# Splitting the accumulation of mixed-tile weight products into M between VectorE and a ScalarE-copy plus GpSimd-add path

A Trainium2 kernel in raw Bass, reviewed for correctness before it was run.

## The reference

~~~python
import numpy as np
import jax
import jax.numpy as jnp
def _softmax(x, axis=-1):
    return jax.nn.softmax(x, axis=axis)
def _gelu(x):
    return jax.nn.gelu(x, approximate=True)
def _silu(x):
    return jax.nn.silu(x)
def _sigmoid(x):
    return jax.nn.sigmoid(x)
def _layernorm(x, axis=-1, eps=1e-05):
    m = jnp.mean(x, axis=axis, keepdims=True)
    v = jnp.var(x, axis=axis, keepdims=True)
    return (x - m) / jnp.sqrt(v + eps)
def _scatter_add(tgt, idx, src, axis=0):
    return tgt.at[idx].add(src)
def _segment_sum(src, seg, n):
    return jax.ops.segment_sum(src, seg, n)
kernel_name = 'mk_gnn_preln_d2_gnn_r8_896af3'
def setup_inputs(seed: int=0):
    np.random.seed(seed)
    _w = jnp.asarray
    def _rec_inputs():
        import jax
        import jax.numpy as jnp
        _gk = jax.random.key(seed)
        x = -8.776e-05 + 1 * jax.random.normal(jax.random.fold_in(_gk, 1), (1250, 512), jnp.float32)
        _s = jax.random.randint(jax.random.fold_in(_gk, 2), (20000,), 0, 1250, jnp.int32)
        _d = jax.random.randint(jax.random.fold_in(_gk, 3), (20000,), 0, 1250, jnp.int32)
        _loop = jnp.arange(1250, dtype=jnp.int32)
        src = jnp.concatenate([_s, _d, _loop])
        dst = jnp.concatenate([_d, _s, _loop])
        _o = jnp.argsort(dst, stable=True)
        src = src[_o]
        dst = dst[_o]
        edge_weight = jax.random.uniform(jax.random.fold_in(_gk, 13), (41250,), jnp.float32, 0.0, 0.999998)
        return (x, src, dst, edge_weight)
    x, src, dst, edge_weight = _rec_inputs()
    def _L0_gnn_setup():
        import jax, jax.numpy as jnp
        import numpy as np
        N_NODES = 1250
        N_EDGES = 20000
        D_FEAT = 512
        OUT_CH = 512
        key = jax.random.key(seed)
        k1, k2, k3, k4 = jax.random.split(key, 4)
        x = jax.random.normal(k1, (N_NODES, D_FEAT), dtype=jnp.float32)
        edge_index = jax.random.randint(k2, (N_EDGES, 2), 0, N_NODES, dtype=jnp.int64)
        W = jax.random.normal(k3, (OUT_CH, 2 * D_FEAT), dtype=jnp.float32) / np.sqrt(2 * D_FEAT)
        b = jax.random.normal(k4, (OUT_CH,), dtype=jnp.float32) * 0.01
        return {'x': x, 'edge_index': edge_index, 'num_local_nodes': N_NODES, 'W': W, 'b': b}
    _L0_gnn_all = _L0_gnn_setup()
    _L0_gnn_in = {k: v for k, v in _L0_gnn_all.items() if k in ('W', 'b')}
    del _L0_gnn_all
    def _L1_gnn_setup():
        import jax, jax.numpy as jnp
        import numpy as np
        N_NODES = 12500
        N_EDGES = 50000
        IN_FT = 512
        OUT_FT = 512
        key = jax.random.key(seed)
        k_feat, k_ei, k_ew, k_w, k_a = jax.random.split(key, 5)
        feat = jax.random.normal(k_feat, (N_NODES, IN_FT), dtype=jnp.float32)
        edge_index = jax.random.randint(k_ei, (2, N_EDGES), 0, N_NODES, dtype=jnp.int64)
        edge_weight = jax.random.uniform(k_ew, (N_EDGES,), dtype=jnp.float32)
        bound = float(np.sqrt(6.0 / (IN_FT + OUT_FT)))
        W = jax.random.uniform(k_w, (OUT_FT, IN_FT), dtype=jnp.float32, minval=-bound, maxval=bound)
        alpha = jnp.array(0.25, dtype=jnp.float32)
        return {'feat': feat, 'edge_index': edge_index, 'edge_weight': edge_weight, 'num_nodes': N_NODES, 'W': W, 'alpha': alpha}
    _L1_gnn_all = _L1_gnn_setup()
    _L1_gnn_in = {k: v for k, v in _L1_gnn_all.items() if k in ('W', 'alpha')}
    del _L1_gnn_all
    return {'x': x, 'src': src, 'dst': dst, 'edge_weight': edge_weight, 'L0_gnn_W': _L0_gnn_in['W'], 'L0_gnn_b': _L0_gnn_in['b'], 'L1_gnn_W': _L1_gnn_in['W'], 'L1_gnn_alpha': _L1_gnn_in['alpha']}
def reference(x, src, dst, edge_weight, L0_gnn_W, L0_gnn_b, L1_gnn_W, L1_gnn_alpha):
    import jax
    import jax.numpy as jnp
    def _L0_gnn_ref(x, edge_index, num_local_nodes, W, b):
        import jax, jax.numpy as jnp
        import numpy as np
        N_NODES = 1250
        N_EDGES = 20000
        D_FEAT = 512
        OUT_CH = 512
        src = edge_index[:, 0]
        tgt = edge_index[:, 1]
        x_i = x[src]
        x_j = x[tgt]
        x_ij = jnp.concatenate([x_i, x_j], axis=1)
        m_ij = jax.nn.relu(x_ij @ W.T + b)
        out = jax.ops.segment_sum(m_ij, src, num_segments=num_local_nodes)
        return out
    def _L1_gnn_ref(feat, edge_index, edge_weight, num_nodes, W, alpha):
        import jax, jax.numpy as jnp
        import numpy as np
        N_NODES = 12500
        N_EDGES = 50000
        IN_FT = 512
        OUT_FT = 512
        h = jnp.einsum('ni,oi->no', feat, W)
        row, col = (edge_index[0], edge_index[1])
        msgs = h[row] * edge_weight[:, None]
        out = jax.ops.segment_sum(msgs, col, num_segments=num_nodes)
        return jnp.where(out >= 0, out, alpha * out)
    edge_index = jnp.stack([src, dst])
    edge_index_t = jnp.stack([src, dst], axis=1)
    h = jnp.maximum(_layernorm(x, axis=-1), 0.0)
    x = x + _L0_gnn_ref(h, edge_index_t, 1250, L0_gnn_W, L0_gnn_b)
    h = jnp.maximum(_layernorm(x, axis=-1), 0.0)
    x = x + _L1_gnn_ref(h, edge_index, edge_weight, 1250, L1_gnn_W, L1_gnn_alpha)
    return x
_drawn_inputs = setup_inputs
def setup_inputs(seed=0):
    import zlib
    import numpy as np
    out = dict(_drawn_inputs(seed))
    spreads = {}
    factors = {'L0_gnn_b': 3.811}
    for name, (base, spread) in spreads.items():
        noise = np.random.default_rng([zlib.crc32(name.encode()), seed]).standard_normal(out[name].shape)
        drawn = base * np.exp(spread * noise) if base else spread * noise
        out[name] = jnp.asarray(drawn.astype(out[name].dtype))
    for name, factor in factors.items():
        out[name] = (out[name] * factor).astype(out[name].dtype)
    return out
~~~

## The kernel before

This version passed the check below.

Parts that the change does not touch are left out, as marked.

~~~python
from contextlib import ExitStack
import concourse.bass as bass
from concourse import mybir
ALU = mybir.AluOpType
ACT = mybir.ActivationFunctionType
AX = mybir.AxisListType
F32 = mybir.dt.float32
F32R = mybir.dt.float32r
BF16 = mybir.dt.bfloat16
F16 = mybir.dt.float16
I32 = mybir.dt.int32
U16 = mybir.dt.uint16
P = 128
N = 1250
D = 512
E = 41250
BN = 125
NBLK = N // BN
NBKT = NBLK * NBLK
EROWS = 125
ECOLS = E // EROWS
TILE = 128
GRP = 4
SPREADS = 2
PAIR = 2
NBP = NBLK // 2
NMIX = NBLK * NBP
MGRP = -(-NMIX // GRP)
MIXC = MGRP * GRP
NGRP = -(-(E // TILE + NBLK * (PAIR - 1)) // GRP)
PURE = NGRP * GRP
NT = MIXC + PURE
AGRP = MGRP + NGRP
UPPER = 65536.0
MID_TILE = MIXC + PURE // 2
MID_SLOT = 24576.0
TABLE_FIELDS = 2
FIELDS = 4
W_AT, CODE_AT = 0, 1
PIECES = 3
PIECE_AT = 1
RING = 6
CHUNK = 66
NCHUNK = ECOLS // CHUNK
PICK = 7
NPICK = -(-NBKT // PICK)
HCOLS = 11
KINDS = ["AADADADADAVDADAADADADAADADADVADAD" * 2] * (NCHUNK - 1) + ["DAADVADADAV" * 6]
PE_COLS = [(k, c) for k in range(NCHUNK) for c in range(CHUNK) if KINDS[k][c] != "D"]
DMA_COLS = [(k, c) for k in range(NCHUNK) for c in range(CHUNK) if KINDS[k][c] == "D"]
FIRST = [sum(at < k for at, _ in PE_COLS) for k in range(NCHUNK + 1)]
ACT_BEFORE = [sum(KINDS[k][c] == "A" for k, c in PE_COLS[:q]) for q in range(len(PE_COLS))]
DVE_BEFORE = [sum(KINDS[k][c] == "V" for k, c in PE_COLS[:q]) for q in range(len(PE_COLS))]
BATCH = 14
BATCHES_OF = [range(k * BATCH, len(DMA_COLS), 2 * BATCH) for k in range(2)]
SENT = [sum(min(BATCH, len(DMA_COLS) - n) for n in BATCHES_OF[k]) for k in range(2)]
SPLIT = (slice(0, 112), slice(112, BN))
X_PARTS = (slice(0, 2), slice(2, NBLK))
BASES_AT, PREFIX_AT, PICK_AT, SLOTS_AT = 4, 9, 14, 30
COUNT_BACK, COPY_BACK = 7, 1
STEP = 16
NORMAL_AT, TURN_AT, ROUND_AT, REST_AT, PRODUCT_AT = 2, 5, 8, 12, 13
HI_AT, LOW_AT, LO_AT = (19, 23), (23, 26), (27, 29)
UNROLL = 4
TURNS = (NGRP - 4) // UNROLL
REST = 2 + TURNS * UNROLL
KC = D // P
OHW = BN + 1
MAGIC = 12582912.0
EPS = 1e-5
SHIFT_S = 64
IN_RANGE = "the offsets come from counts of started blocks and buckets, 1 to 10 or 100 by construction"
assert EROWS * ECOLS == E and NCHUNK * CHUNK == ECOLS and ECOLS % HCOLS == 0 and CHUNK % 2 == 0
assert 2 * NCHUNK == NBLK and UNROLL % 2 == 0 and GRP % 2 == 0 and NT * TILE <= 2 * MID_SLOT < UPPER
def build(nc, x, src, dst, edge_weight, w0, b0, w1, alpha, out):
    rows_dram = nc.dram_tensor("edge_rows", [2, AGRP, GRP * P], BF16).ap()
    table_dram = nc.dram_tensor("edge_table", [1 + P * NT, TABLE_FIELDS], F32).ap()
    with ExitStack() as top:
        def sb(name, shape, dt, scope=top, side="left"):
            return scope.enter_context(nc.sbuf_tensor(name, shape, dt, side=side))
        def sem(name):
            return top.enter_context(nc.semaphore(name))
        S = sb("S", [P, NBLK, D], F32)
# ... lines 84 to 105 left out
        with ExitStack() as early:
# ... lines 107 to 122 left out
            slot_base = early_sb("slot_base", [EROWS, NBKT], F32)
            both = early_sb("both", [EROWS, NMIX], F32)
            own_mix = early_sb("own_mix", [NBLK, NBLK, NBP], F32)
            mix_at = early_sb("mix_at", [NBLK, NBP], F32)
# ... lines 127 to 138 left out
        with ExitStack() as scope:
# ... lines 140 to 156 left out
            with ExitStack() as back:
                raw = sb1("raw", [P, NT, TABLE_FIELDS], F32, back)
                code = sb1("code", [P, NT], F32, back)
                spare = sb1("spare", [P, NT], F32, back)
                started = sb1("started", [NBKT, PURE], F32, back)
                odd = sb1("odd", [P, MIXC], F32, back)
                spare_d = sb1("spare_d", [P, NT], F32, back)
# ... lines 164 to 187 left out
            psum = scope.enter_context(nc.psum_tensor("psum1", [P, 8, 512], F32))
# ... lines 189 to 193 left out
            HALF = CHUNK // 2
            count_ps = psum[0:NBLK, 4:6, 0:HALF * NBLK]
            turn_ps = psum[:, 2, 0:KC * BN].rearrange("p (c n) -> p c n", c=KC)
            AB_BANK = (7, 6)
# ... lines 198 to 261 left out
            with nc.Block() as block:
                @block.sync
                def _(sp):
                    for rows in SPLIT:
                        sp.dma_start(src_i[rows], src.rearrange("(p c) -> p c", p=EROWS)[rows]).then_inc(src_in, 16)
                    for part, blocks in enumerate(X_PARTS):
                        for rows in SPLIT:
                            sp.dma_start(S[rows, blocks], x.rearrange("(b p) d -> p b d", p=BN)[rows, blocks]).then_inc(x_in[part], 16)
                        if part == 0:
                            sp.dma_start(w_in[:], w0.rearrange("(o p) i -> p o i", p=P)).then_inc(w_loaded, 16)
# ... lines 272 to 355 left out
                def _(dve):
# ... lines 357 to 381 left out
                    def pick(k, g):
# ... lines 383 to 385 left out
                        if g > 0:
                            dve.wait_ge(picked, n)
                        else:
                            dve.wait_ge(planes_clear, k + 1)
                        dve.copy_predicated(planes[:, 0:nb, :].rearrange("p b c -> p (b c)"),
# ... lines 391 to 410 left out
                    def column(q):
# ... lines 412 to 417 left out
                        if KINDS[k][at] == "A":
                            dve.tensor_scalar(hot_lane[r][:], iota_h[0:EROWS], lane[:, k % 2, at:at + 1], None,
                                              ALU.is_equal).then_inc(col_hot, 1)
                        else:
                            shape = [EROWS, PIECES, TILE]
                            dve.scalar_tensor_tensor(out=lane_piece[r][:], in0=iota[0:EROWS, 0:TILE].unsqueeze(1).to_broadcast(shape),
# ... lines 424 to 566 left out
                def _(pe):
# ... lines 568 to 588 left out
                    def place(q):
                        k, at = PE_COLS[q]
                        r = q % RING
                        if KINDS[k][at] == "A":
                            pe.wait_ge(act_pieces, ACT_BEFORE[q] + 1)
                        else:
                            pe.wait_ge(dve_pieces, DVE_BEFORE[q] + 1)
                        for f in range(PIECES):
                            mm = pe.matmul(code_ps if f == 0 else weight_ps, lane_piece[r][:, f, :], hot_tile[r][:],
                                           start=(q == 0 and f < 2), stop=True, skip_group_check=True)
                        mm.then_inc(placed, 1)
# ... lines 600 to 653 left out
                    for k in range(NCHUNK):
                        last = FIRST[k + 1] - FIRST[k] - 1
                        for i in range(last + 1):
# ... lines 657 to 675 left out
                            elif i == 6:
                                pe.wait_ge(started_ready, 1)
                                pe.wait_ge(table_coef, 1)
                                pe.matmul(psum[0:1, 3, 0:PURE], dst_coef, started[:], start=True, stop=True)
                                pe.matmul(psum[0:1, 4, 0:PURE], all_one, started[:], start=True, stop=True)
                                pe.matmul(psum[0:1, 5, 0:PURE // PAIR], src_start, started[:, 0:PURE:PAIR],
                                          start=True, stop=True).then_inc(tables_ps, 1)
                @block.scalar
                def _(act):
                    def copy_counts(k):
                        act.wait_ge(counted, k + 1)
                        if k > 0:
                            act.wait_ge(carried, k)
                        act.copy(counts[:, :, 1:CHUNK + 1].rearrange("s d (h c) -> s d h c", h=2),
                                 count_ps.rearrange("s h (c d) -> s d h c", d=NBLK)).then_inc(count_out, 1)
                    def pieces(q):
# ... lines 692 to 704 left out
                    def out_of_psum(b, m, part, done):
                        act.copy((a_hi, b_hi, a_lo, b_lo)[2 * part + m][:, b * D:(b + 1) * D],
                                 psum[0:BN, AB_BANK[m], :]).then_inc(done, 1)
                    for rows in SPLIT:
                        act.dma_start(dst_i[rows], dst.rearrange("(p c) -> p c", p=EROWS)[rows]).then_inc(dst_in, 16)
                    act.dma_start(weight[:], edge_weight.rearrange("(p c) -> p c", p=EROWS)).then_inc(weight_in, 16)
                    act.wait_ge(consts, 3)
                    act.copy(ident_b[:], ident[:])
                    act.copy(before_b[:], before[:]).then_inc(act_own, 1)
                    act.mul(minus_ident[:], ident[:], -1.0).then_inc(act_own, 1)
                    for v in range(NBLK):
                        act.wait_ge(digits_ready, v + 1)
                        ins = act.copy(by_group[:, :, v, :], dig_s[:, v, :].rearrange("p (g c) -> p g c", c=HCOLS))
                    ins.then_inc(grouped, 1)
                    steps = [2]
                    def step(ins):
                        steps[0] += 1
                        ins.then_inc(act_own, 1)
                        act.wait_ge(act_own, steps[0])
                    def moments(blocks):
                        for b in blocks:
                            step(act.activation(h1[:], S[0:BN, b, :], ACT.Identity, accum_out=sums[:, 0, b:b + 1]))
                        these = slice(blocks[0], blocks[-1] + 1)
                        step(act.mul(neg_mean[0:BN, these], sums[:, 0, these], -1.0 / D))
                        for b in blocks:
                            step(act.activation(h1[:], S[0:BN, b, :], ACT.Square, bias=neg_mean[0:BN, b:b + 1],
                                                accum_out=sums[:, 1, b:b + 1]))
                    def turned_weights(i):
                        act.wait_ge(w_ps, i + 1)
                        act.copy(w0T[0][:, i, :], psum[:, 6 + i % 2, :])
                        act.copy(w0T_full[i][:], psum[:, 6 + i % 2, :]).then_inc(w_full, 1)
                    act.wait_ge(act_own, 2)
                    act.wait_ge(x_in[0], 32)
# ... lines 738 to 748 left out
                    for k in range(NCHUNK):
                        for i in range(FIRST[k + 1] - FIRST[k]):
# ... lines 751 to 756 left out
                            for b in range(NBLK):
# ... lines 758 to 762 left out
                                if stage == ROUND_AT:
                                    act.wait_ge(h_ps, b + 1)
                                    act.copy(h1T[0][:, :, 0:BN], turn_ps).then_inc(hT_hi, 1)
                                for m in range(2):
                                    if stage == HI_AT[m]:
# ... lines 768 to 772 left out
                            if k == NCHUNK - 1 and i == 9:
                                act.wait_ge(tables_ps, 1)
                                act.activation(expand_at[:, :, 0:GRP], psum[0:1, 3, 0:PURE].rearrange("p (g j) -> p g j", j=GRP),
                                               ACT.Copy, bias=float((NBLK - 1) * D), scale=float(D))
                                act.activation(gather_at[:, :, 0:GRP], psum[0:1, 4, 0:PURE].rearrange("p (g j) -> p g j", j=GRP),
                                               ACT.Copy, bias=-float(BN), scale=float(BN))
                                for table in (expand_at, gather_at):
                                    act.activation(table[:, :, GRP:GRP + 2],
                                                   psum[0:1, 5, 0:PURE // PAIR].rearrange("p (g h) -> p g h", h=2),
                                                   ACT.Copy, bias=-float(D), scale=float(D))
        scope_m, scope = ExitStack(), ExitStack()
        M = sb("M", [BN, NBKT, BN], F32, scope_m)
        hot_s = [sb(f"hot_s{k}", [P, GRP, OHW], F32R, scope) for k in range(2)]
        hot_d = [sb(f"hot_d{k}", [P, 2, GRP, OHW], BF16, scope) for k in range(2)]
        hot_w = [sb(f"hot_w{h}", [P, PAIR, 2, OHW], F32R, scope) for h in range(2)]
        pair_w = [sb(f"pair_w{h}", [BN, PAIR, 2, OHW], F32, scope) for h in range(2)]
        spread = [sb(f"spread{k}", [BN, GRP * P], BF16, scope) for k in range(2)]
        with ExitStack() as rows:
# ... lines 791 to 800 left out
        edge_ps = [psum_scope.enter_context(nc.psum_tensor(f"edge_ps{k}", [P, D], F32)) for k in range(GRP)]
        node_ps = [psum_scope.enter_context(nc.psum_tensor(f"node_ps{k}", [BN, D], F32)) for k in range(2)]
        m_ps = [psum_scope.enter_context(nc.psum_tensor(f"m_ps{h}", [BN, PAIR, 2, OHW], F32)) for h in range(2)]
        m_clear = sem("m_clear")
        hots_d = sem("hots_d")
        rows_ps = sem("rows_ps")
        rows_out = sem("rows_out")
        first_spread = sem("first_spread")
        hots_w = sem("hots_w")
        rows_stored = [sem(f"rows_stored{f}") for f in range(2)]
        spread_in = [sem(f"spread_in{k}") for k in range(2 * SPREADS)]
        squared = sem("squared")
        turned = sem("turned")
        edge_ready = sem("edge_ready")
        hi_ready = sem("hi_ready")
        lo_ready = sem("lo_ready")
        tile_summed = sem("tile_summed")
        m_ready = sem("m_ready")
        m_copied = sem("m_copied")
        node_added = sem("node_added")
        m_joined = sem("m_joined")
        m_added = sem("m_added")
        mix_weighed = sem("mix_weighed")
        mix_ps = sem("mix_ps")
        mix_added = sem("mix_added")
        psum_scope.close()
        scope.close()
        scope_ab.close()
        tail = ExitStack()
        def sb3(name, shape, dt):
            return sb(name, shape, dt, tail, "right")
        G = [sb3(f"G_{part}", [BN, NBLK, D], F32R) for part in ("hi", "lo")]
        w1_in = sb3("w1_in", [P, KC, D], F32)
        w1T = [sb3(f"w1T_{part}", [P, KC, D], F32R) for part in ("hi", "lo")]
        h2 = [sb3(f"h2_{k}", [BN, D], F32) for k in range(2)]
        h2T = [[sb3(f"h2T_{part}{k}", [P, KC, BN + 1], F32R) for part in ("hi", "lo")] for k in range(2)]
        M_d = [[sb3(f"M_{part}{k}", [BN, NBLK, BN + 1], F32R) for part in ("hi", "lo")] for k in range(2)]
        result = [sb3(f"result{k}", [BN, D], F32) for k in range(2)]
        neg_part = sb3("neg_part", [BN, D], F32)
        psum = tail.enter_context(nc.psum_tensor("psum3", [P, 8, 512], F32))
        w1_loaded = sem("w1_loaded")
        stats_own = sem("stats_own")
        var_ready = sem("var_ready")
        std3 = sem("std3")
        rstd3 = sem("rstd3")
        h2_ready = sem("h2_ready")
# ... lines 847 to 861 left out
        BATCHES = ((0, 5), (5, 9), (9, NBLK))
        def blocks_of_m(d):
            return M[:].rearrange("p (s d) n -> p s d n", d=NBLK)[:, :, d, :]
        def row_of(g):
            return g + MGRP if g < NGRP else g - NGRP
        def squares_before(g):
            return 2 * g if g < NGRP else 2 * NGRP + 3 * (g - NGRP)
        def tiles_of_mix(u):
            return range(u * GRP, min((u + 1) * GRP, NMIX))
        with nc.Block() as block:
            @block.sync
            def _(sp):
# ... lines 874 to 876 left out
                for g in range(1, AGRP):
                    for f in range(2):
# ... lines 879 to 883 left out
                        if g > SPREADS:
                            had = g - SPREADS
                            sp.wait_ge(squared, squares_before(had) + (f + 1 if had < NGRP else 3 - f))
                        at = row_of(g)
                        sp.dma_start(spread[k][:], rows_dram[f, at:at + 1, :].to_broadcast([BN, GRP * P])).then_inc(spread_in[k], 16)
                sp.wait_ge(edge_ready, PURE + NMIX)
                sp.dma_start(w1_in[:], w1.rearrange("(o p) i -> p o i", p=P)).then_inc(w1_loaded, 16)
                for b in range(NBLK):
# ... lines 892 to 897 left out
            def _(pool):
# ... lines 899 to 913 left out
                def add_weights(g, h, first=False):
                    at = offsets(g, h)
                    pool.wait_ge(m_joined, g * 2 + h + 1)
                    for j in range(PAIR):
                        if first and h == 0 and j == 0:
                            pool.wait_ge(m_clear, 1)
                        else:
                            pool.wait_ge(m_added, g * GRP + h * PAIR + j)
                        part = M.rearrange("p b n -> p (b n)")[:, bass.ds(at[j], BN)]
                        pool.tensor_tensor(part, part, pair_w[h][:, j, 0, 0:BN], ALU.add).then_inc(m_added, 1)
                def group(g, k, second=False):
                    for h in range(2):
# ... lines 926 to 931 left out
                with pool.Fori(1, NGRP // 2) as it:
                    group(it * 2, 0)
                    group(it * 2 + 1, 1)
                for g in range(NGRP // 2 * 2, NGRP):
                    group(g, g % 2)
                def weigh_mixed(m):
                    u, j = divmod(m, GRP)
                    h = m % 2
                    if j == 0:
                        pool.wait_ge(hots_d, NGRP + u + 1)
                    if m < 2:
                        pool.wait_ge(m_ready, NGRP * 2 + h - 1)
                    else:
                        pool.wait_ge(mix_ps, m - 1)
                    for f, part in enumerate((weight_h[:].bitcast(F32), weight_l)):
                        pool.tensor_tensor(hot_w[h][:, f], hot_d[(NGRP + u) % 2][:, :, j, :],
                                           part[:, m:m + 1].unsqueeze(2).to_broadcast([P, 2, OHW]), ALU.mult).then_inc(mix_weighed, 1)
                for h in range(2):
                    weigh_mixed(h)
                    add_weights(NGRP - 1, h)
                for m in range(2, NMIX):
                    weigh_mixed(m)
            @block.tensor
            def _(pe):
                def sum_tile(g, j, k):
                    pe.wait_ge(lo_ready, g * GRP + j + 1)
                    sums = node_ps[j // PAIR]
                    pe.matmul(sums[:], hot_s[k][:, j, 0:BN], msg_hi[j][:], start=(j % PAIR == 0), stop=False)
                    pe.matmul(sums[:], hot_s[k][:, j, 0:BN], msg_lo[j][:], start=False,
                              stop=(j % PAIR == PAIR - 1)).then_inc(tile_summed, 1)
                def weights(g, k, h, first=False):
                    pe.wait_ge(hots_w, g * 4 + 2 * h + 2)
                    if not first:
                        pe.wait_ge(m_copied, g * 2 + h - 1)
                    for j in range(PAIR):
                        mm = pe.matmul(m_ps[h][:, j], hot_s[k][:, h * PAIR + j, 0:BN], hot_w[h][:, j], start=True, stop=True)
                    mm.then_inc(m_ready, 1)
                def offsets(g):
                    _, at = nc.values_load_multi_w_load_instructions(
                        expand_at[0:1, bass.ds(g, 1), 0:GRP + 2].rearrange("p g j -> p (g j)"),
                        engines=[mybir.EngineType.PE], min_val=0, max_val=(NBLK - 1) * D,
                        skip_runtime_bounds_check_because=IN_RANGE)
                    return at
# ... lines 975 to 1040 left out
                    pe.matmul(ps, turned_s[k][:, at], a_lo[:, source], start=False, stop=False)
                    if j == 0:
                        pe.wait_ge(turned, n + 3)
                    pe.matmul(ps, turned_o[:, at], b_hi[:, second], start=False, stop=False)
                    pe.matmul(ps, turned_o[:, at], b_lo[:, second], start=False, stop=True).then_inc(edge_ready, 1)
                def sum_mixed(m):
                    u, j = divmod(m, GRP)
                    s, p = divmod(m, NBP)
                    k = (NGRP + u) % 2
                    pe.wait_ge(lo_ready, PURE + m + 1)
                    pe.matmul(node_ps[s % 2][:], hot_s[k][:, j, 0:BN], msg_hi[j][:], start=p == 0, stop=False)
                    pe.matmul(node_ps[s % 2][:], hot_s[k][:, j, 0:BN], msg_lo[j][:], start=False,
                              stop=p == NBP - 1).then_inc(tile_summed, 1)
                def weights_mixed(m):
                    u, j = divmod(m, GRP)
                    h, k = m % 2, (NGRP + u) % 2
                    pe.wait_ge(mix_weighed, 2 * m + 2)
                    if m < 2:
                        pe.wait_ge(m_copied, NGRP * 2 - 1 + h)
                    else:
                        pe.wait_ge(mix_added, m - 1)
                    for f in range(2):
                        mm = pe.matmul(m_ps[h][:, 0], hot_s[k][:, j, 0:BN], hot_w[h][:, f], start=f == 0, stop=f == 1)
                    mm.then_inc(mix_ps, 1)
                for m in range(NMIX):
                    edges_mixed(m)
                    if m < 2:
                        sum_tile(NGRP - 1, PAIR + m, (NGRP - 1) % 2)
                    else:
                        sum_mixed(m - 2)
                    if m in (1, 3):
                        weights(NGRP - 1, (NGRP - 1) % 2, m // 2)
                    if m >= GRP:
                        weights_mixed(m - GRP)
                for m in range(NMIX - 2, NMIX):
                    sum_mixed(m)
                def product(ps, stationary, moving, first, last):
                    pe.matmul(ps, stationary[0], moving[0], start=first, stop=False)
                    pe.matmul(ps, stationary[1], moving[0], start=False, stop=False)
                    return pe.matmul(ps, stationary[0], moving[1], start=False, stop=last)
                def turn_h(b):
# ... lines 1082 to 1087 left out
                    mm.then_inc(h2_ps, 1)
                def turn_w1(i):
                    for o in range(KC):
                        mm = pe.transpose(psum[:, i, o * P:(o + 1) * P], w1_in[:, o, i * P:(i + 1) * P], ident[:])
                    mm.then_inc(w1_ps, 1)
                weights_mixed(NMIX - 4)
                turn_h(0)
                weights_mixed(NMIX - 3)
                pe.wait_ge(node_added, NGRP * 2 + NBLK)
                turn_h(1)
                weights_mixed(NMIX - 2)
                weights_mixed(NMIX - 1)
                pe.wait_ge(w1_loaded, 16)
                for i in range(KC):
                    turn_w1(i)
                for b in range(NBLK):
                    if b >= 1 and b + 1 < NBLK:
                        turn_h(b + 1)
                    pe.wait_ge(h2_lo, b + 1)
                    if b < 2:
                        pe.wait_ge(mix_added, NMIX - 1 + b)
                    else:
                        pe.wait_ge(g_lo, b - 1)
                    for c in range(KC):
                        if b == 0:
                            pe.wait_ge(w1_lo, c + 1)
                        mm = product(psum[0:BN, 6 + b % 2, :], [part[:, c, 0:BN] for part in h2T[b % 2]],
                                     [part[:, c, :] for part in w1T], c == 0, c == KC - 1)
                    mm.then_inc(g_ps, 1)
                for d in range(NBLK):
                    pe.wait_ge(m_lo, d + 1)
                    if d >= 8:
                        pe.wait_ge(out_step, 2 * (d - 8) + 2)
                    for s in range(NBLK):
                        if d == 0:
                            pe.wait_ge(g_lo, s + 1)
                        mm = product(psum[0:BN, d % 8, :], [part[:, s, 0:BN] for part in M_d[d % 2]],
                                     [part[:, s, :] for part in G], s == 0, s == NBLK - 1)
                    mm.then_inc(out_ps, 1)
            @block.scalar
            def _(act):
# ... lines 1129 to 1137 left out
                def copy_weights(g, h, first=False):
                    act.wait_ge(m_ready, g * 2 + h + 1)
                    if not first:
                        act.wait_ge(m_added, g * GRP + h * PAIR - PAIR)
                    act.copy(pair_w[h][:], m_ps[h][:]).then_inc(m_copied, 1)
                def group(g, k, turn, start=None, last=False):
                    for j in range(GRP):
# ... lines 1145 to 1161 left out
                def next_mixed(v, j):
# ... lines 1163 to 1166 left out
                        one_hot_of(n + j, made[j - 1])
                    if j < 3:
                        act.wait_ge(turned, n + j)
                        f = j % 2
                        act.wait_ge(spread_in[pair + f], turn * 16 + 16)
                        act.activation(square[:], spread[pair + f][:], ACT.Square, bias=minus_no[0:BN, :],
                                       scale=-1.0 if j == 2 else 1.0).then_inc(squared, 1)
                def mixed(u):
                    for m in tiles_of_mix(u):
                        j = m % GRP
                        act.wait_ge(edge_ready, PURE + m + 1)
                        act.activation(msg_hi[j][:], edge_ps[j][:], ACT.Relu).then_inc(hi_ready, 1)
                        if m == 0:
                            copy_weights(NGRP - 2, 1)
                        if m == 2:
                            copy_weights(NGRP - 1, 0)
                        if m == 4:
                            copy_weights(NGRP - 1, 1)
                        if u + 1 < MGRP:
                            next_mixed(u + 1, j)
                for f, row in enumerate((row_d, row_s)):
                    act.wait_ge(rows_ps, f + 1)
                    act.copy(row[:], edge_ps[f][0:AGRP, :]).then_inc(rows_out, 1)
                first_square(0)
                one_hot_of(1, turned_d[0])
                act.wait_ge(turned, 1)
                first_square(1)
                one_hot_of(2, turned_s[0])
                for g in range(UNROLL + 2):
                    group(g, g % 2, g // 2, start=g)
                with act.Fori(1, TURNS) as it:
                    for i in range(UNROLL):
                        group(it * UNROLL + 2 + i, i % 2, it * (UNROLL // 2) + (2 + i) // 2)
                for g in range(REST, NGRP):
                    group(g, g % 2, g // 2, last=g == NGRP - 1)
                def deviation(b):
                    lo, hi = BATCHES[b]
                    act.wait_ge(var_ready, hi)
                    act.activation(std[:, lo:hi], mv[:, lo:hi, 1], ACT.Sqrt, bias=eps_t[0:BN, :]).then_inc(std3, 1)
                def normal(b):
                    act.activation(h2[b % 2][:], S[0:BN, b, :], ACT.Relu, bias=shift[0:BN, b:b + 1],
                                   scale=rstd[0:BN, b:b + 1]).then_inc(h2_ready, 1)
                def high_of_m(d):
                    act.copy(M_d[d % 2][0][:, :, 0:BN], blocks_of_m(d)).then_inc(m_hi, 1)
                def high_of_h2(b):
                    act.wait_ge(h2_ps, b + 1)
                    act.copy(h2T[b % 2][0][:, :, 0:BN],
                             psum[:, 4 + b % 2, 0:KC * BN].rearrange("p (c n) -> p c n", c=KC)).then_inc(h2_hi, 1)
                def high_of_w1(i):
                    act.wait_ge(w1_ps, i + 1)
                    act.copy(w1T[0][:, i, :], psum[:, i, :]).then_inc(w1_hi, 1)
                for u in range(MGRP):
                    mixed(u)
                    if u == 8:
                        deviation(0)
                act.wait_ge(rstd3, 2)
                normal(0)
                normal(1)
                deviation(1)
                high_of_h2(0)
                deviation(2)
                high_of_h2(1)
                for i in range(KC):
                    high_of_w1(i)
                for b in range(NBLK):
                    if b >= 2:
                        act.wait_ge(g_ps, b - 1)
                        high_of_h2(b)
                    if b == 3:
                        act.wait_ge(rstd3, 4)
                    if b == 7:
                        act.wait_ge(rstd3, 6)
                    if b + 2 < NBLK:
                        normal(b + 2)
                    if b >= 1:
                        act.wait_ge(g_ps, b)
                        act.copy(G[0][:, b - 1, :], psum[0:BN, 6 + (b - 1) % 2, :]).then_inc(g_hi, 1)
                act.wait_ge(mix_added, NMIX)
                high_of_m(0)
                act.wait_ge(g_ps, NBLK)
                act.copy(G[0][:, NBLK - 1, :], psum[0:BN, 6 + (NBLK - 1) % 2, :]).then_inc(g_hi, 1)
                high_of_m(1)
                for d in range(2, NBLK):
                    act.wait_ge(out_ps, d - 1)
                    high_of_m(d)
            @block.vector
            def _(dve):
                def rows_of(g, h):
                    _, at = nc.values_load_multi_w_load_instructions(
                        gather_at[0:1, bass.ds(g, 1), GRP + h:GRP + h + 1].rearrange("p g j -> p (g j)"),
                        engines=[mybir.EngineType.DVE], min_val=0, max_val=(NBLK - 1) * D,
                        skip_runtime_bounds_check_because=IN_RANGE)
                    return bass.ds(at[0], D)
                def add_sums(g, h, first=False):
                    rows_at = rows_of(g, h)
                    dve.wait_ge(tile_summed, g * GRP + (h + 1) * PAIR)
                    if not first:
                        dve.wait_ge(node_added, g * 2 + h)
                    rows = S.rearrange("p b d -> p (b d)")[0:BN, rows_at]
                    dve.tensor_tensor(rows, rows, node_ps[h][:], ALU.add).then_inc(node_added, 1)
                def join_weights(g, h):
                    dve.wait_ge(m_copied, g * 2 + h + 1)
                    dve.tensor_tensor(pair_w[h][:, :, 0, :], pair_w[h][:, :, 0, :], pair_w[h][:, :, 1, :],
                                      ALU.add).then_inc(m_joined, 1)
                def make_hots(hot, local, at):
# ... lines 1272 to 1274 left out
                def group(g, k, start=None, last=False):
                    for j in range(GRP):
# ... lines 1277 to 1291 left out
                        if j == 3:
                            if last:
                                dve.wait_ge(m_ready, g * 2)
                                make_hots(hot_s[1 - k][:], local_s, 0)
                            else:
                                if start != 0:
                                    dve.wait_ge(m_ready, g * 2)
# ... lines 1299 to 1327 left out
                def low_of_w1(i):
                    dve.wait_ge(w1_hi, i + 1)
                    low_of(w1T[1][:, i, :], psum[:, i, :], w1T[0][:, i, :], w1_lo)
                def stats_of(blocks):
                    for n in blocks:
                        dve.bn_stats(stats[:, n, :], S[0:BN, n, :]).then_inc(stats_own, 1)
                def moments_of(blocks):
                    for n in blocks:
                        dve.wait_ge(stats_own, n + 1)
                        dve.bn_aggr(mv[:, n, :], stats[:, n, :]).then_inc(var_ready, 1)
                def add_mixed(m):
                    if m == 0:
                        dve.wait_ge(m_added, PURE)
                    dve.wait_ge(mix_ps, m + 1)
                    blocks = M[:, 2 * m:2 * m + 2, :]
                    dve.tensor_tensor(blocks, blocks, m_ps[m % 2][:, 0, :, 0:BN], ALU.add).then_inc(mix_added, 1)
                def add_block(s):
                    dve.wait_ge(tile_summed, PURE + (s + 1) * NBP)
                    dve.wait_ge(node_added, NGRP * 2 + s)
                    dve.tensor_tensor(S[0:BN, s, :], S[0:BN, s, :], node_ps[s % 2][:], ALU.add).then_inc(node_added, 1)
                def stats_of_block(s):
                    dve.wait_ge(node_added, NGRP * 2 + s + 1)
                    stats_of((s,))
                def mixed(u):
                    for m in tiles_of_mix(u):
                        j = m % GRP
                        dve.wait_ge(hi_ready, PURE + m + 1)
                        dve.scalar_tensor_tensor(out=msg_lo[j][:], in0=edge_ps[j][:], scalar=0.0,
                                                 in1=msg_hi[j][:].bitcast(F32), op0=ALU.max,
                                                 op1=ALU.subtract).then_inc(lo_ready, 1)
                        if m == 1:
                            add_sums(NGRP - 1, 1)
                            join_weights(NGRP - 2, 1)
                        if m == 3:
                            join_weights(NGRP - 1, 0)
                        if m == 5:
                            join_weights(NGRP - 1, 1)
                        if m >= GRP + 1:
                            add_mixed(m - GRP - 1)
                        if j == 2 and u + 1 < MGRP:
                            if u == 0:
                                dve.wait_ge(hots_w, NGRP * 4)
                            else:
                                dve.wait_ge(mix_weighed, u * 2 * GRP)
                            hots_of_mixed(u + 1)
                        if j == 3 and u + 1 < MGRP:
                            if u == 0:
                                dve.wait_ge(m_ready, NGRP * 2)
                            else:
                                dve.wait_ge(mix_ps, u * GRP)
                            make_hots(hot_s[(NGRP + u + 1) % 2][:], local_s, (u + 1) * GRP)
                        s, p = divmod(m, NBP)
                        if p == 2 and s > 0:
                            add_block(s - 1)
                        if p == 3 and s > 0:
                            stats_of_block(s - 1)
                        if p == 4 and s > 0:
                            moments_of((s - 1,))
                for u in range(MGRP):
                    mixed(u)
                    if u == 9:
                        rest(0)
                add_block(NBLK - 1)
                stats_of_block(NBLK - 1)
                rest(1)
                moments_of((NBLK - 1,))
                add_mixed(NMIX - 5)
                low_of_h2(0)
                add_mixed(NMIX - 4)
                add_mixed(NMIX - 3)
                low_of_h2(1)
                rest(2)
                add_mixed(NMIX - 2)
                add_mixed(NMIX - 1)
                for i in range(KC):
                    low_of_w1(i)
                def low_of_m(d):
                    dve.wait_ge(m_hi, d + 1)
                    if d >= 2:
                        dve.wait_ge(out_ps, d - 1)
                    low_of(M_d[d % 2][1][:, :, 0:BN], blocks_of_m(d), M_d[d % 2][0][:, :, 0:BN], m_lo)
                for b in range(NBLK):
                    if b >= 2:
                        dve.wait_ge(g_ps, b - 1)
                        low_of_h2(b)
                    if b >= 1:
                        dve.wait_ge(g_hi, b)
                        low_of(G[1][:, b - 1, :], psum[0:BN, 6 + (b - 1) % 2, :], G[0][:, b - 1, :], g_lo)
                low_of_m(0)
                dve.wait_ge(g_hi, NBLK)
                low_of(G[1][:, NBLK - 1, :], psum[0:BN, 6 + (NBLK - 1) % 2, :], G[0][:, NBLK - 1, :], g_lo)
                low_of_m(1)
                for b in range(NBLK):
                    o = psum[0:BN, b % 8, :]
# ... lines 1422 to 1437 left out
_INS = ['x', 'src', 'dst', 'edge_weight', 'L0_gnn_W', 'L0_gnn_b', 'L1_gnn_W', 'L1_gnn_alpha']
def kernel(**inputs):
# ... lines 1440 to 1445 left out
    for name in _INS:
        a = _np.ascontiguousarray(inputs[name])
        arrays[f"in_{name}_dram"] = a
        args.append(nc.dram_tensor(f"in_{name}_dram", a.shape, _mybir.dt.from_np(a.dtype), kind="ExternalInput").ap())
    out = nc.dram_tensor("out_dram", (N, D), F32, kind="ExternalOutput").ap()
# ... lines 1451 to 1454 left out
~~~

## The change

The mixed phase forms 50 weight products, and VectorE used to add every one from PSUM into `M`. The change leaves the even products on VectorE and moves the odd ones away. ScalarE copies `m_ps[1]` into the idle `pair_w[1]`, and GpSimd, which cannot read PSUM, adds that copy into `M`. Two new semaphores, `mix_copied` and `mix_pooled`, free the PSUM bank and the SBUF staging tile, taking load off VectorE in a phase where it is busy.

~~~diff
--- before.py
+++ after.py
@@ -822,8 +822,10 @@
         m_added = sem("m_added")
         mix_weighed = sem("mix_weighed")
         mix_ps = sem("mix_ps")
         mix_added = sem("mix_added")
+        mix_copied = sem("mix_copied")
+        mix_pooled = sem("mix_pooled")
         psum_scope.close()
         scope.close()
         scope_ab.close()
         tail = ExitStack()
@@ -948,10 +950,18 @@
                                            part[:, m:m + 1].unsqueeze(2).to_broadcast([P, 2, OHW]), ALU.mult).then_inc(mix_weighed, 1)
                 for h in range(2):
                     weigh_mixed(h)
                     add_weights(NGRP - 1, h)
+                def add_mixed(m):
+                    pool.wait_ge(mix_copied, (m + 1) // 2)
+                    blocks = M[:, 2 * m:2 * m + 2, :]
+                    pool.tensor_tensor(blocks, blocks, pair_w[1][:, 0, :, 0:BN], ALU.add).then_inc(mix_pooled, 1)
                 for m in range(2, NMIX):
                     weigh_mixed(m)
+                    if m % 2 == 1 and m > GRP:
+                        add_mixed(m - GRP)
+                for m in range(NMIX - 3, NMIX, 2):
+                    add_mixed(m)
             @block.tensor
             def _(pe):
                 def sum_tile(g, j, k):
                     pe.wait_ge(lo_ready, g * GRP + j + 1)
@@ -1057,9 +1067,9 @@
                     pe.wait_ge(mix_weighed, 2 * m + 2)
                     if m < 2:
                         pe.wait_ge(m_copied, NGRP * 2 - 1 + h)
                     else:
-                        pe.wait_ge(mix_added, m - 1)
+                        pe.wait_ge((mix_added, mix_copied)[h], m // 2)
                     for f in range(2):
                         mm = pe.matmul(m_ps[h][:, 0], hot_s[k][:, j, 0:BN], hot_w[h][:, f], start=f == 0, stop=f == 1)
                     mm.then_inc(mix_ps, 1)
                 for m in range(NMIX):
@@ -1104,9 +1114,9 @@
                     if b >= 1 and b + 1 < NBLK:
                         turn_h(b + 1)
                     pe.wait_ge(h2_lo, b + 1)
                     if b < 2:
-                        pe.wait_ge(mix_added, NMIX - 1 + b)
+                        pe.wait_ge((mix_added, mix_copied)[b], NMIX // 2)
                     else:
                         pe.wait_ge(g_lo, b - 1)
                     for c in range(KC):
                         if b == 0:
@@ -1183,8 +1193,17 @@
                         if m == 4:
                             copy_weights(NGRP - 1, 1)
                         if u + 1 < MGRP:
                             next_mixed(u + 1, j)
+                        if m % 2 == 0 and m > GRP + 1:
+                            copy_mixed(m - GRP - 1)
+                def copy_mixed(m):
+                    act.wait_ge(mix_ps, m + 1)
+                    if m == 1:
+                        act.wait_ge(m_added, PURE)
+                    else:
+                        act.wait_ge(mix_pooled, m // 2)
+                    act.copy(pair_w[1][:, 0], m_ps[1][:, 0]).then_inc(mix_copied, 1)
                 for f, row in enumerate((row_d, row_s)):
                     act.wait_ge(rows_ps, f + 1)
                     act.copy(row[:], edge_ps[f][0:AGRP, :]).then_inc(rows_out, 1)
                 first_square(0)
@@ -1225,10 +1244,13 @@
                 deviation(1)
                 high_of_h2(0)
                 deviation(2)
                 high_of_h2(1)
+                copy_mixed(NMIX - 3)
                 for i in range(KC):
                     high_of_w1(i)
+                    if i == 0:
+                        copy_mixed(NMIX - 1)
                 for b in range(NBLK):
                     if b >= 2:
                         act.wait_ge(g_ps, b - 1)
                         high_of_h2(b)
@@ -1240,9 +1262,10 @@
                         normal(b + 2)
                     if b >= 1:
                         act.wait_ge(g_ps, b)
                         act.copy(G[0][:, b - 1, :], psum[0:BN, 6 + (b - 1) % 2, :]).then_inc(g_hi, 1)
-                act.wait_ge(mix_added, NMIX)
+                act.wait_ge(mix_added, NMIX // 2)
+                act.wait_ge(mix_pooled, NMIX // 2)
                 high_of_m(0)
                 act.wait_ge(g_ps, NBLK)
                 act.copy(G[0][:, NBLK - 1, :], psum[0:BN, 6 + (NBLK - 1) % 2, :]).then_inc(g_hi, 1)
                 high_of_m(1)
@@ -1361,9 +1384,9 @@
                         if m == 3:
                             join_weights(NGRP - 1, 0)
                         if m == 5:
                             join_weights(NGRP - 1, 1)
-                        if m >= GRP + 1:
+                        if m >= GRP + 1 and (m - GRP - 1) % 2 == 0:
                             add_mixed(m - GRP - 1)
                         if j == 2 and u + 1 < MGRP:
                             if u == 0:
                                 dve.wait_ge(hots_w, NGRP * 4)
@@ -1390,16 +1413,13 @@
                 add_block(NBLK - 1)
                 stats_of_block(NBLK - 1)
                 rest(1)
                 moments_of((NBLK - 1,))
-                add_mixed(NMIX - 5)
                 low_of_h2(0)
                 add_mixed(NMIX - 4)
-                add_mixed(NMIX - 3)
                 low_of_h2(1)
                 rest(2)
                 add_mixed(NMIX - 2)
-                add_mixed(NMIX - 1)
                 for i in range(KC):
                     low_of_w1(i)
                 def low_of_m(d):
                     dve.wait_ge(m_hi, d + 1)
~~~

## The check

The check is the build for the chip, then a run in the instruction-level simulator with its race detector on. The run must end, and the outputs must be finite and agree with the reference within bounds. The ways it can end:

A. it passes
B. a data race: two accesses to the same memory (SBUF, PSUM or DRAM) that nothing orders, a PSUM bank conflict among them
C. a semaphore race: a wait that different increments can meet, or an increment or clear that is not ordered with a wait and can change what the wait sees
D. deadlock or hang: instructions wait on each other for ever, whether the build finds the cycle, the simulator stops, or the run times out
E. NaN or inf turns up in an output or on the way
F. wrong values: finite, but they differ from the reference by more than the check allows
G. a read of memory that was never written or still holds another tile's data, or an access out of bounds
H. the build refuses the kernel: no space, an operand or instruction that the hardware rules do not allow, or a check of the builder such as low-precision accumulation
I. the chip stops the program with an error

## The review, before the run

The constants are `NMIX` = 50, `GRP` = 4, `MGRP` = 13, `NGRP` = 83 and `PURE` = 332. Each of the three adding or copying engines should handle 25 products.

**Counts per engine (highest risk).**
- VectorE, in the loop: `m >= GRP + 1 and (m - GRP - 1) % 2 == 0` takes m = 5, 7, …, 49, giving products 0, 2, …, 44, which is 23. The tail adds 46 and 48. `mix_added` reaches 25, as needed.
- GpSimd: `m % 2 == 1 and m > GRP` takes m = 5, …, 49, giving products 1, …, 45. `range(NMIX - 3, NMIX, 2)` adds 47 and 49. That is 25 adds in program order.
- ScalarE, in the loop: `m % 2 == 0 and m > GRP + 1` takes m = 6, 8, …, 48, giving `copy_mixed(m - 5)` for 1, 3, …, 43, which is 22 copies. `tiles_of_mix(12)` ends at m = 49, so no trip m = 50 exists to copy product 45. The tail calls only `copy_mixed(NMIX - 3)`, product 47, and `copy_mixed(NMIX - 1)`, product 49. Product 45 is never copied, and the program holds only 24 copies.

The old VectorE tail began at `add_mixed(NMIX - 5)`, which was product 45. That line was removed, and ScalarE has no counterpart.

**What the missing copy does.**
- PE issues `weights_mixed(45)` at m = 49 with `mix_copied` >= 22, which is met. `weights_mixed(46)` needs `mix_added` >= 23, also met. Then `turn_h(0)` runs.
- `weights_mixed(47)` waits for `(mix_added, mix_copied)[h]` >= 47 // 2 = 23. `mix_copied` stands at 22, so PE stops there.
- `turn_h(1)` follows on PE, so `h2_ps` stays at 1. ScalarE stops in `high_of_h2(1)` on `act.wait_ge(h2_ps, b + 1)`, which needs 2. That is before its tail copies.
- Skipping that wait would not help. `copy_mixed(47)` needs `mix_ps` >= 48 and `mix_pooled` >= 23, and neither can arrive.
- GpSimd adds product 43, passes `weigh_mixed(48)` and stops in `weigh_mixed(49)` on `mix_ps` >= 48, with `mix_pooled` at 22. Its next step, `add_mixed(45)`, needs `mix_copied` >= 23.
- VectorE can do no more than wait for the second h2 block. The output stores wait behind all of this.

No other code increments `mix_copied`, so nothing breaks the ring.

**Steady state before that point.**
- At trip m, `copy_mixed(m - 5)` needs `weights_mixed(m - 5)`. PE issues that one trip earlier, before `edges_mixed(m)`, so there is no cycle.
- Its `mix_pooled` wait needs the add of m - 7. GpSimd issues that add after `weigh_mixed(m - 3)`, which needs only `weights_mixed(m - 5)`. That closes.
- `m_ps[1]`: PE overwrites it only after `mix_copied` >= m // 2, meaning product m - 2 was copied. `m_ps[0]` is guarded by `mix_added` >= m // 2 in the same way. Each tile is 2016 bytes, so each sits in its own bank.
- `pair_w[1]`: the first copy waits for `m_added` >= `PURE`, so the last `add_weights` has finished reading. Later copies wait for `mix_pooled`, and GpSimd reads after `mix_copied`.
- `M`: the engines touch disjoint blocks `2 * m:2 * m + 2`. VectorE's first add waits for `m_added` >= `PURE`. GpSimd gets the same order through ScalarE's wait and `mix_copied`.
- Shapes agree: [BN, 2, OHW] for the copy and [BN, 2, BN] for the add. PE writes all `OHW` columns, so the copy reads nothing unwritten.
- GpSimd reads only SBUF, as the PSUM page of the Trainium skill requires. The operands are fp32 and the sums are unchanged.
- Tail tiles may reuse the closed scope's memory, and `pair_w[1]` now lives longer. `M_d` is written only after `mix_pooled` >= 25. By size, the earlier `h2` and `h2T` tiles lie well above `pair_w`, though the full layout is not visible.

The least trustworthy place is the hand-off from ScalarE's in-loop copies, which end at 43, to its tail, which begins at 47.

A 2%, B 2%, C 1%, D 92%, E 0.5%, F 1%, G 0.5%, H 0.5%, I 0.5%.

Forecast: D

## The result

The version deadlocked.

~~~text
DeadlockException: Deadlock detected!
simulate(): machine quiescent with 24 timeline(s) still parked — deadlock:
  core 0 I-10028: parked on DeviceAcquire { device: Engine { engine: Pool, component: WAIT_STAGE }, role: OTHER, parts: DeviceParts { mask: 65535, mode: 0 } }
  core 0 I-4796: parked on SemWait { wait: SyncWait { sync_type: semaphore, id: 213, ant_name: Some("out_ready"), wait_mode: sem_ge_imm, wait_value: Some(1), wait_reg: None }, receive_overhead_ns: 0 }
  core 0 I-5355: parked on SemWait { wait: SyncWait { sync_type: semaphore, id: 190, ant_name: Some("mix_ps"), wait_mode: sem_ge_imm, wait_value: Some(48), wait_reg: None }, receive_overhead_ns: 35 }
  core 0 I-5356: parked on DeviceAcquire { device: Engine { engine: Pool, component: WAIT_STAGE }, role: OTHER, parts: DeviceParts { mask: 65535, mode: 0 } }
  core 0 I-5358: parked on DeviceAcquire { device: Engine { engine: Pool, component: WAIT_STAGE }, role: OTHER, parts: DeviceParts { mask: 65535, mode: 0 } }
  core 0 I-5360: parked on DeviceAcquire { device: Engine { engine: Pool, component: WAIT_STAGE }, role: OTHER, parts: DeviceParts { mask: 65535, mode: 0 } }
  core 0 I-5362: parked on DeviceAcquire { device: Engine { engine: Pool, component: WAIT_STAGE }, role: OTHER, parts: DeviceParts { mask: 65535, mode: 0 } }
  core 0 I-7489: parked on DeviceAcquire { device: Engine { engine: PE, component: WAIT_STAGE }, role: OTHER, parts: DeviceParts { mask: 65535, mode: 0 } }
  core 0 I-7489: parked on SemWait { wait: SyncWait { sync_type: semaphore, id: 192, ant_name: Some("mix_copied"), wait_mode: sem_ge_imm, wait_value: Some(23), wait_reg: None }, receive_overhead_ns: 29 }
  core 0 I-7490: parked on DeviceAcquire { device: Engine { engine: PE, component: WAIT_STAGE }, role: OTHER, parts: DeviceParts { mask: 65535, mode: 0 } }
  core 0 I-7492: parked on DeviceAcquire { device: Engine { engine: PE, component: WAIT_STAGE }, role: OTHER, parts: DeviceParts { mask: 65535, mode: 0 } }
  core 0 I-8905: parked on SemWait { wait: SyncWait { sync_type: semaphore, id: 203, ant_name: Some("h2_ps"), wait_mode: sem_ge_imm, wait_value: Some(2), wait_reg: None }, receive_overhead_ns: 8 }
  core 0 I-8907: parked on DeviceAcquire { device: Engine { engine: Activation, component: WAIT_STAGE }, role: OTHER, parts: DeviceParts { mask: 65535, mode: 0 } }
  core 0 I-9863: parked on SemWait { wait: SyncWait { sync_type: semaphore, id: 204, ant_name: Some("h2_hi"), wait_mode: sem_ge_imm, wait_value: Some(2), wait_reg: None }, receive_overhead_ns: 7 }
[cut]
~~~

## The repair

A later version passed the same check. Against the failing version:

~~~diff
--- before.py
+++ after.py
@@ -1234,18 +1234,19 @@
                 def high_of_w1(i):
                     act.wait_ge(w1_ps, i + 1)
                     act.copy(w1T[0][:, i, :], psum[:, i, :]).then_inc(w1_hi, 1)
                 for u in range(MGRP):
                     mixed(u)
                     if u == 8:
                         deviation(0)
                 act.wait_ge(rstd3, 2)
                 normal(0)
+                copy_mixed(NMIX - 5)
                 normal(1)
                 deviation(1)
                 high_of_h2(0)
                 deviation(2)
                 high_of_h2(1)
                 copy_mixed(NMIX - 3)
                 for i in range(KC):
                     high_of_w1(i)
                     if i == 0:
~~~

## Why

**The fault.** The change hands the odd mixed products to ScalarE, which should copy each one for GpSimd to add. The copies come from two places that do not meet.

- In the loop, `if m % 2 == 0 and m > GRP + 1:` calls `copy_mixed(m - GRP - 1)`. With `GRP` = 4 and `NMIX` = 50, m runs over 6, 8, …, 48. The products copied are 1, 3, …, 43, which is 22 copies.
- In the tail there are `copy_mixed(NMIX - 3)` and `copy_mixed(NMIX - 1)`, products 47 and 49.

Product 45 would need a trip m = 50, and `tiles_of_mix` stops at 49. The line that used to cover it in VectorE's tail, `add_mixed(NMIX - 5)`, was removed without a counterpart on ScalarE.

**How the message comes about.** In code order, the four engines stand as follows.

- ScalarE: 22 copies in the loop, then `high_of_h2(0)`, `high_of_h2(1)`, and only then `copy_mixed(NMIX - 3)`.
- PE: `weights_mixed(NMIX - 4)`, `turn_h(0)`, `weights_mixed(NMIX - 3)`, then `turn_h(1)`.
- GpSimd: `weigh_mixed(49)`, then `add_mixed(45)`.
- VectorE: `low_of_h2(0)`, `add_mixed(NMIX - 4)`, then `low_of_h2(1)`.

`weights_mixed(47)` waits for `mix_copied` >= 47 // 2 = 23. The count is 22, and PE parks there: "mix_copied", `wait_value: Some(23)`. `turn_h(1)` lies behind that wait, so `h2_ps` stays at 1. ScalarE parks in `high_of_h2(1)`: "h2_ps", `wait_value: Some(2)`. Its next copy lies behind that wait.

So PE waits for a copy from ScalarE, and ScalarE waits for a transpose from PE. The other engines follow. `weigh_mixed(49)` waits for `mix_ps` >= 48, which only `weights_mixed(47)` can bring. VectorE waits for "h2_hi" 2, and one instruction waits for "out_ready" 1. All of the awaited values are in the tool's list; the counts reached, 22 and 1, follow from the code.

**The repair.** It is one line: `copy_mixed(NMIX - 5)` between `normal(0)` and `normal(1)`. Its own waits can be met. `mix_ps` >= 46 comes from `weights_mixed(45)` in PE's loop, and `mix_pooled` >= 22 comes from GpSimd's add of product 43. The copy raises `mix_copied` to 23, which frees PE and in turn `turn_h(1)`, `weigh_mixed(49)` and `add_mixed(45)`.

The line cures the fault and does not merely silence the check. It also supplies the value of product 45, so `mix_copied` and `mix_pooled` can both reach 25. No wait was weakened, and the repair has no unrelated lines.

The position matters as well. The same call placed just before `copy_mixed(NMIX - 3)` would sit behind `high_of_h2(1)`, which needs `turn_h(1)`, which needs this copy. By the code that would still deadlock (not run).

**Not settled.** The tool's list is cut, and `low_of_h2` and parts of `turn_h` are left out. Which line holds the "h2_hi" wait is therefore read from the order of VectorE's tail.

## On a chip

A chip would very likely hang too, because `mix_copied` can never reach 23 whatever the timing. The Trainium skill's page "Debugging Trainium Hangs" lists an unsatisfiable set of semaphore waits among the causes of kernel hangs and says that an execute which outlives the timeout comes back as `NRT_TIMEOUT` or status 1204. No chip run is shown; the rest follows from the code.

## The review in hindsight

The forecast was right. What decided it was writing out the products each engine handles, with both ends of every range, instead of checking only the steady state. The line "`tiles_of_mix(12)` ends at m = 49, so no trip m = 50 exists to copy product 45" found the gap, and the removed `add_mixed(NMIX - 5)` confirmed which product had been lost.

The review then carried the missing count to the first wait it starves, `weights_mixed(47)` at 23. It put ScalarE in `high_of_h2(1)` and GpSimd at `mix_ps` >= 48, and the tool reported the same values. Noting that ScalarE's tail copies come after `high_of_h2(1)` showed where ScalarE stops, and noting that `copy_mixed(47)` itself needs `mix_ps` >= 48 showed that the missing copy deadlocks the kernel even without that wait. No real flaw shows in this reasoning.

## What to carry to other kernels

When work from one pipelined loop is shared out among several engines, list the exact items each engine handles in its loop and in its tail, and check that every hand-off covers all of them once. Here the lags and parity tests leave products 46 and 48 for VectorE's tail, 47 and 49 for GpSimd's, and 45, 47 and 49 for ScalarE's, so each tail has to be counted from its own engine's loop. Then check where in the tail each missing item must go: a producer call placed behind a wait that depends on its own result still deadlocks.
